# A change to a kernel

A Trainium2 kernel in raw Bass. Each change is traced through the code before it is run; then its result is given, and at the end why.

## The inputs

The reference program's inputs, by name, type and shape:

~~~text
x: float32 [12500, 64]
src: int32 [200000]
dst: int32 [200000]
edge_attr_2: float32 [200000, 2]
edge_type_8: int32 [200000]
L0_gnn_W1: float32 [9, 64, 64]
L0_gnn_root1: float32 [64, 64]
L0_gnn_b1: float32 [64]
L0_gnn_W2: float32 [9, 64, 64]
L0_gnn_root2: float32 [64, 64]
L0_gnn_b2: float32 [64]
L1_gnn_W1: float32 [8, 64, 64]
L1_gnn_root1: float32 [64, 64]
L1_gnn_b1: float32 [64]
L1_gnn_W2: float32 [8, 64, 64]
L1_gnn_root2: float32 [64, 64]
L1_gnn_b2: float32 [64]
~~~

## The kernel

This version passes the check below. Lines that stand in the diff are not repeated here, as marked.

~~~python
from contextlib import ExitStack
import concourse.bass as bass
from concourse import mybir
FP32 = mybir.dt.float32
INT32 = mybir.dt.int32
ALU = mybir.AluOpType
ACT = mybir.ActivationFunctionType
AX = mybir.AxisListType
NODES, EDGES, D = 12500, 200000, 64
P = 128
WINDOW = 128
ROWS = -(-NODES // P)
NODES_UP = ROWS * P
GROUP = 14
# ... lines 15 to 21 stand in the diff
LAYER_K = [SPLINE_K, SPLINE_K, RELATIONS, RELATIONS]
LAYERS = len(LAYER_K)
LAST_N = 1 << 17
MAX_PASSES = -(-(NODES + 1) // WINDOW)
PARTS = [(0, 24), (24, 48), (48, 72), (72, ROWS)]
LONGEST = max(b - a for a, b in PARTS)
BATCH = 8
BATCHES = -(-ROWS // BATCH)
EPS = 1e-5
MUL, ADD, SUB, MAX = ALU.mult, ALU.add, ALU.subtract, ALU.max
BANK = 512
SPLITS = {SPLINE_K: 2, RELATIONS: 1}
assert GROUPS % 2 == 0 and GROUP % CHUNK == 0
def gnn_kernel(nc, x, src, dst, attr, etype, weights, roots, biases, out):
    ctx = ExitStack()
    with ctx:
        def sb(name, shape, dt=FP32):
            return ctx.enter_context(nc.sbuf_tensor(name, shape, dt))
# ... lines 40 to 46 stand in the diff
        rel = sb("rel", [P, TILES])
        srcs = sb("srcs", [P, TILES + 2 * GROUP], INT32)
        relation = sb("relation", [P, TILES])
        rows = sb("rows", [P, 2, GROUP, D])
        index = sb("index", [P, 2, GROUP], INT32)
        coef = sb("coef", [P, GROUP, SPLINE_K])
        relq = sb("relq", [P, GROUP])
        S = sb("S", [P, GROUP, WINDOW])
        M = sb("M", [P, GROUP, SPLINE_K * D])
        A_sb = sb("A_sb", [P, SPLINE_K * D])
        AT_sb = sb("AT_sb", [P, 5, P])
        acc_in = sb("acc_in", [P, D])
        acc_sum = sb("acc_sum", [P, D])
        acc_init = sb("acc_init", [P, ROWS, D])
        flat = M[:, :, :].rearrange("p t n -> p (t n)")
        attr_sb = flat[:, 0:2 * TILES].rearrange("p (a t) -> p a t", a=2)
        etype_sb = flat[:, 2 * TILES:3 * TILES].bitcast(INT32)
        squares = [flat[:, 3 * TILES + i * LONGEST * D:3 * TILES + (i + 1) * LONGEST * D] for i in range(2)]
        dst_sb = acc_init[:, :, :].rearrange("p r f -> p (r f)")[:, 0:TILES].bitcast(INT32)
        hT_sb = sb("hT_sb", [P, 2, 4 * P])
        W_sb = [sb(f"W{l}", [P, 5, D]) for l in range(LAYERS)]
        root_sb = [sb(f"root{l}", [P, 2 * D]) for l in range(LAYERS)]
        bias_sb = [sb(f"bias{l}", [P, D]) for l in range(LAYERS)]
        ident = sb("ident", [P, P])
        node_i = sb("node_i", [P, WINDOW], INT32)
        node = sb("node", [P, WINDOW])
        eps = sb("eps", [P, 1])
        zeros = sb("zeros", [P, D])
        least = sb("least", [P, 2, GROUPS])
        ends = sb("ends", [GROUPS, 2])
        ends_wide = sb("ends_wide", [GROUPS, 2, P])
        ends_i = sb("ends_i", [1, 2, GROUPS], INT32)
        span = sb("span", [1, GROUPS])
        tab = sb("tab", [1, GROUPS, 2], INT32)
        mean = sb("mean", [P, ROWS])
        var = sb("var", [P, ROWS])
        std = sb("std", [P, ROWS])
        A = ctx.enter_context(nc.psum_tensor("A", [P, 2, 1024], FP32))
        AT = ctx.enter_context(nc.psum_tensor("AT", [P, 2, 512], FP32))
        O = ctx.enter_context(nc.psum_tensor("O", [P, 2, 512], FP32))
        s_x = [sem(f"s_x{i}") for i in range(len(PARTS))]
        s_acc_back = [sem(f"s_acc_back{i}") for i in range(len(PARTS))]
        s_edges = [sem(f"s_edges_{n}") for n in ("src", "dst", "attr", "type")]
        s_weights = sem("s_weights")
        s_root_zero = sem("s_root_zero")
        s_const = sem("s_const")
# ... lines 93 to 99 stand in the diff
        s_std = sem("s_std")
        s_h = sem("s_h")
        s_table = sem("s_table")
        s_finished = sem("s_finished")
        s_hT = sem("s_hT")
# ... lines 105 to 110 stand in the diff
        s_tab_ends = sem("s_tab_ends")
        s_tab_wide = sem("s_tab_wide")
        s_tab = sem("s_tab")
        s_index = sem("s_index")
        s_gathered = [[sem(f"s_gathered{a}_{c}") for c in range(CHUNKS)] for a in range(2)]
        s_rel = sem("s_rel")
        s_coef = sem("s_coef")
        s_vec_chunk = sem("s_vec_chunk")
        s_chunk_free = sem("s_chunk_free")
        s_A_sb = sem("s_A_sb")
        s_AT = sem("s_AT")
        s_AT_sb = sem("s_AT_sb")
        s_O = sem("s_O")
# ... lines 124 to 133 stand in the diff
            return reg
        @block.sync
        def _(eng):
            eng.dma_start(dst_sb, dst).then_inc(s_edges[1], 16)
            for i, (a, b) in enumerate(PARTS):
                eng.dma_start(xres[:, a:b, :], node_view(x, a, b)).then_inc(s_x[i], 16)
                if i == 0:
                    eng.dma_start(attr_sb, attr).then_inc(s_edges[2], 16)
            eng.dma_start(etype_sb, etype).then_inc(s_edges[3], 16)
            eng.dma_start(srcs[:, 0:TILES], src).then_inc(s_edges[0], 16)
            eng.dma_start(srcs[:, TILES:], src[:, 0:2 * GROUP]).then_inc(s_edges[0], 16)
            eng.dma_start(acc_in[:, :], x[0:P, :]).then_inc(s_acc_load, 16)
            passes = counter(eng, "sync_passes")
            first_row = counter(eng, "sync_first_row")
            stores = counter(eng, "sync_stores")
            sums = counter(eng, "sync_sums")
            for l in range(LAYERS):
                if l in table:
                    for i, (a, b) in enumerate(PARTS):
                        eng.wait_ge(s_h, len(PARTS) * (l // 2) + i + 1)
                        eng.dma_start(node_view(table[l], a, b), h[:, a:b, :]).then_inc(s_table, 16)
                eng.wait_ge(s_init, BATCHES * (l + 1))
                eng.dma_start(node_view(acc[l], 0, ROWS), acc_init[:, :, :]).then_inc(s_acc_init, 16)
                eng.dma_start(acc[l][NODES_UP:ACC_ROWS, :], zeros[:, :]).then_inc(s_acc_store, 16)
                eng.wait_ge(s_acc_init, 16 * (l + 1))
                if l == 0:
                    eng.wait_ge(s_tab, 1)
                with eng.Fori(0, GROUPS) as g:
                    start = eng.value_load(tab[0:1, bass.ds(g, 1), 0:1].rearrange("p a b -> p (a b)"),
                                           min_val=0, max_val=NODES)
                    count = eng.value_load(tab[0:1, bass.ds(g, 1), 1:2].rearrange("p a b -> p (a b)"),
                                           min_val=1, max_val=MAX_PASSES)
                    eng.reg_mov(first_row, start)
                    with eng.Fori(0, count):
                        n = eng.snap(passes, min_val=0, max_val=LAST_N)
                        window = acc[l][bass.ds(eng.snap(first_row, min_val=0, max_val=NODES), WINDOW), :]
                        eng.reg_mov(stores, n * 16 + 16 * (l + 1))
                        eng.reg_mov(sums, n + (l + 2))
                        eng.wait_ge(s_acc_store, stores)
                        eng.wait_ge(s_sum, sums)
                        eng.dma_start(acc_in[:, :], window).then_inc(s_acc_load, 16)
                        eng.wait_ge(s_sum, n + (l + 3))
                        eng.dma_start(window, acc_sum[:, :]).then_inc(s_acc_store, 16)
                        eng.reg_add(passes, passes, 1)
                        eng.reg_add(first_row, first_row, WINDOW)
                n = eng.snap(passes, min_val=0, max_val=LAST_N)
# ... lines 180 to 193 stand in the diff
            eng.wait_ge(s_pool, 1)
# ... lines 195 to 232 stand in the diff
            for l in range(LAYERS):
                full, rest = divmod(LAYER_K[l] * D, P)
                eng.dma_start(root_sb[l][0:D, 0:D], roots[l]).then_inc(s_weights, 16)
                eng.dma_start(root_sb[l][D:P, D:2 * D], roots[l]).then_inc(s_weights, 16)
                eng.dma_start(bias_sb[l][:, :], biases[l].rearrange("(a f) -> a f", a=1).to_broadcast([P, D]))\
                   .then_inc(s_weights, 16)
                eng.dma_start(W_sb[l][:, 0:full, :],
                              weights[l][0:full * P, :].rearrange("(c p) f -> p c f", p=P)).then_inc(s_weights, 16)
                if rest:
                    eng.dma_start(W_sb[l][0:rest, full, :], weights[l][full * P:, :]).then_inc(s_weights, 16)
            def norm(done):
                for i, (a, b) in enumerate(PARTS):
                    count = len(PARTS) * done + i
                    eng.wait_ge(s_centred, count + 1)
                    if count >= 2:
                        eng.wait_ge(s_var, count - 1)
                    eng.activation(squares[i % 2][:, 0:(b - a) * D], h[:, a:b, :].rearrange("p r f -> p (r f)"),
                                   ACT.Square).then_inc(s_squares, 1)
                    if i:
                        deviation(done, i - 1)
                deviation(done, len(PARTS) - 1)
            def deviation(done, i):
                a, b = PARTS[i]
                eng.wait_ge(s_var, len(PARTS) * done + i + 1)
                eng.activation(std[:, a:b], var[:, a:b], ACT.Sqrt, bias=eps[:, 0:1], scale=1.0 / D)                   .then_inc(s_std, 1)
            def evacuate_A(l, n):
                eng.wait_ge(s_chunk_free, n * CHUNKS + CHUNKS)
                eng.wait_ge(s_AT, n + (l + 1))
                banks, width = SPLITS[LAYER_K[l]], LAYER_K[l] * D
                eng.activation(A_sb[:, 0:width].rearrange("p (b n) -> p b n", b=banks),
                               A[:, bass.ds((n + 1) % 2, 1), 0:banks * BANK]
                               .rearrange("p a (b n) -> p (a b) n", b=banks)[:, :, 0:width // banks],
                               ACT.Copy).then_inc(s_A_sb, 1)
            def evacuate_AT(l, n):
                full, rest = divmod(LAYER_K[l] * D, P)
                eng.wait_ge(s_AT, n + (l + 2))
                eng.wait_ge(s_O, n + (l + 1))
                last = eng.activation(AT_sb[:, 0:full, :].rearrange("p c n -> p (c n)"),
                                      AT[:, 0, 0:full * P], ACT.Copy)
                if rest:
                    last = eng.activation(AT_sb[0:rest, full, :], AT[0:rest, 1, 0:P], ACT.Copy)
                last.then_inc(s_AT_sb, 1)
# ... lines 275 to 284 stand in the diff
                        eng.wait_ge(s_root, l * BATCHES + b - 1)
                    w = min(BATCH, ROWS - b * BATCH) * D
                    eng.activation(hT_sb[:, b % 2, 0:w], AT[:, b % 2, 0:w], ACT.Relu).then_inc(s_hT_sb, 1)
                if l == 0:
                    eng.wait_ge(s_tab, 1)
                with eng.Fori(0, GROUPS) as g:
                    count = eng.value_load(tab[0:1, bass.ds(g, 1), 1:2].rearrange("p a b -> p (a b)"),
                                           min_val=1, max_val=MAX_PASSES)
                    with eng.Fori(0, count):
                        n = eng.snap(passes, min_val=0, max_val=LAST_N)
                        evacuate_A(l, n)
                        evacuate_AT(l, n)
                        eng.reg_add(passes, passes, 1)
                n = eng.snap(passes, min_val=0, max_val=LAST_N)
                evacuate_A(l, n)
                evacuate_AT(l, n)
        @block.tensor
        def _(eng):
            eng.wait_ge(s_const, 2)
            eng.wait_ge(s_node, 1)
            def transpose_batch(l, b):
                part = next(i for i, (lo, hi) in enumerate(PARTS) if b * BATCH < hi)
                if l in table:
                    eng.wait_ge(s_h, len(PARTS) * (l // 2) + part + 1)
                else:
                    eng.wait_ge(s_acc_back[part], 16 * l)
                if b >= 2:
                    eng.wait_ge(s_hT_sb, l * BATCHES + b - 1)
                n = min(BATCH, ROWS - b * BATCH) // 2
                for t in range(n):
                    r = b * BATCH + 2 * t
                    last = eng.transpose(AT[:, b % 2, t * P:(t + 1) * P],
                                         h[:, r:r + 2, :].rearrange("p r f -> p (r f)"), ident[:, :])
                last.then_inc(s_hT, 1)
            def root_batch(l, b):
                eng.wait_ge(s_hT_sb, l * BATCHES + b + 1)
                if b >= 2:
                    eng.wait_ge(s_init, l * BATCHES + b - 1)
                n = min(BATCH, ROWS - b * BATCH) // 2
                for t in range(n):
                    last = eng.matmul(O[:, b % 2, t * 2 * D:(t + 1) * 2 * D], hT_sb[:, b % 2, t * P:(t + 1) * P],
                                      root_sb[l][:, :], start=True, stop=True)
                last.then_inc(s_root, 1)
            def group_tables():
                eng.wait_ge(s_tab_min, 1)
                for i in range(2):
                    last = eng.transpose(AT[0:GROUPS, 0, i * P:(i + 1) * P], least[:, i, :], ident[:, :])
                last.then_inc(s_tab_T, 1)
                eng.wait_ge(s_tab_ends, 1)
                for i in range(2):
                    last = eng.matmul(O[:, 0, i * P:i * P + GROUPS], ends_wide[:, i, :], ident[0:GROUPS, 0:GROUPS],
                                      start=True, stop=True)
                last.then_inc(s_tab_wide, 1)
            def transpose_A(l, n):
                full, rest = divmod(LAYER_K[l] * D, P)
                eng.wait_ge(s_A_sb, n + (l + 2))
                eng.wait_ge(s_AT_sb, n + (l + 1))
                for c in range(full):
                    last = eng.transpose(AT[:, 0, c * P:(c + 1) * P], A_sb[:, c * P:(c + 1) * P], ident[:, :])
                if rest:
                    last = eng.transpose(AT[0:rest, 1, 0:P], A_sb[:, full * P:full * P + rest], ident[:, :])
                last.then_inc(s_AT, 1)
            def project(l, n):
                full, rest = divmod(LAYER_K[l] * D, P)
                eng.wait_ge(s_AT_sb, n + (l + 2))
                eng.wait_ge(s_sum, n + (l + 1))
                for c in range(full):
                    last = eng.matmul(O[:, 0, 0:D], AT_sb[:, c, :], W_sb[l][:, c, :],
                                      start=(c == 0), stop=(c == full - 1 and not rest))
                if rest:
                    last = eng.matmul(O[:, 0, 0:D], AT_sb[0:rest, full, :], W_sb[l][0:rest, full, :],
                                      start=False, stop=True)
                last.then_inc(s_O, 1)
            passes = counter(eng, "tensor_passes")
            for l in range(LAYERS):
                if l == 0:
                    group_tables()
                    eng.wait_ge(s_tab, 1)
                    eng.wait_ge(s_weights, 16 * sum(4 + (k * D % P > 0) for k in LAYER_K))
                    eng.sem_inc(s_chunk_free, CHUNKS)
                    eng.sem_inc(s_AT, 1)
                    eng.sem_inc(s_O, 1)
                transpose_batch(l, 0)
                for b in range(BATCHES):
                    if b + 1 < BATCHES:
# ... lines 370 to 396 stand in the diff
        @block.vector
        def _(eng):
            steps = [0]
            def step(ins):
                steps[0] += 1
                ins.then_inc(s_v, 1)
            def settled():
                eng.wait_ge(s_v, steps[0])
            for l in range(LAYERS):
                step(eng.memset(root_sb[l][:, :], 0.0))
            settled()
            eng.memset(eps[:, :], EPS).then_inc(s_root_zero, 1)
            eng.memset(zeros[:, :], 0.0)
            eng.memset(A[:, :, :], 0.0).then_inc(s_node, 1)
            eng.wait_ge(s_const, 2)
# ... lines 412 to 419 stand in the diff
                        eng.wait_ge(s_x[i], 16)
                    else:
                        eng.wait_ge(s_acc_back[i], 16 * 2)
                        step(eng.scalar_tensor_tensor(out=xres[:, a:b, :], in0=h[:, a:b, :], scalar=0.0,
                                                      in1=xres[:, a:b, :], op0=MAX, op1=ADD))
# ... lines 425 to 434 stand in the diff
                        scaled(done, i - 2)
                variance(done, len(PARTS) - 1)
                scaled(done, len(PARTS) - 2)
                scaled(done, len(PARTS) - 1)
            def variance(done, i):
                a, b = PARTS[i]
                eng.wait_ge(s_squares, len(PARTS) * done + i + 1)
                eng.tensor_reduce(var[:, a:b], squares[i % 2][:, 0:(b - a) * D].rearrange("p (r f) -> p r f", f=D),
                                  AX.X, ADD).then_inc(s_var, 1)
            def scaled(done, i):
                a, b = PARTS[i]
                eng.wait_ge(s_std, len(PARTS) * done + i + 1)
                step(eng.reciprocal(std[:, a:b], std[:, a:b]))
                settled()
                eng.scalar_tensor_tensor(out=h[:, a:b, :], in0=h[:, a:b, :], scalar=0.0,
                                         in1=wide(std[:, a:b], D), op0=MAX, op1=MUL).then_inc(s_h, 1)
            def group_tables():
                eng.wait_ge(s_edges[1], 16)
                step(eng.tensor_copy(rel[:, :], dst_sb))
                settled()
                by_group = rel[:, :].rearrange("p (g t) -> p g t", t=GROUP)
                step(eng.tensor_reduce(least[:, 0, :], by_group, AX.X, ALU.min))
                eng.tensor_reduce(least[:, 1, :], by_group, AX.X, MAX).then_inc(s_tab_min, 1)
                eng.wait_ge(s_tab_T, 1)
                step(eng.tensor_reduce(ends[:, 0:1], AT[0:GROUPS, 0, 0:P], AX.X, ALU.min))
                step(eng.tensor_reduce(ends[:, 1:2], AT[0:GROUPS, 0, P:2 * P], AX.X, MAX))
                settled()
                eng.tensor_copy(ends_wide[:, :, :], ends[:, :].unsqueeze(2).to_broadcast([GROUPS, 2, P]))\
                   .then_inc(s_tab_ends, 1)
                eng.wait_ge(s_tab_wide, 1)
                step(eng.tensor_tensor(by_group, by_group,
                                       O[:, 0, 0:GROUPS].unsqueeze(2).to_broadcast([P, GROUPS, GROUP]), SUB))
                step(eng.tensor_copy(ends_i[0:1, :, :],
                                     O[0:1, 0, 0:2 * P].rearrange("p (a g) -> p a g", a=2)[:, :, 0:GROUPS]))
                settled()
                step(eng.tensor_tensor(ends_i[0:1, 1, :], ends_i[0:1, 1, :], ends_i[0:1, 0, :], SUB))
                step(eng.tensor_copy(tab[0:1, :, 0], ends_i[0:1, 0, :]))
                settled()
                step(eng.tensor_scalar(ends_i[0:1, 1, :], ends_i[0:1, 1, :], WINDOW.bit_length() - 1, None,
                                       ALU.arith_shift_right))
                settled()
                step(eng.tensor_scalar(span[0:1, :], ends_i[0:1, 1, :], 1.0, None, ADD))
                settled()
                eng.tensor_copy(tab[0:1, :, 1], span[0:1, :]).then_inc(s_tab, 1)
            def group_coef(l, tile0):
                if LAYER_K[l] == SPLINE_K:
                    return eng.tensor_tensor(
                        coef[:, :, :].rearrange("p t (i j) -> p t i j", j=3),
                        basis[:, 0, bass.ds(tile0, GROUP), :].unsqueeze(3).to_broadcast([P, GROUP, 3, 3]),
                        basis[:, 1, bass.ds(tile0, GROUP), :].unsqueeze(2).to_broadcast([P, GROUP, 3, 3]), MUL)
                return eng.tensor_tensor(
                    coef[:, :, 0:RELATIONS],
                    relation[:, bass.ds(tile0, GROUP)].unsqueeze(2).to_broadcast([P, GROUP, RELATIONS]),
                    node[:, 0:RELATIONS].unsqueeze(1).to_broadcast([P, GROUP, RELATIONS]), ALU.is_equal)
            def flush(l, n):
                eng.wait_ge(s_O, n + (l + 2))
                eng.wait_ge(s_acc_load, n * 16 + 16)
                eng.tensor_tensor(acc_sum[:, :], O[:, 0, 0:D], acc_in[:, :], ADD).then_inc(s_sum, 1)
            passes = counter(eng, "vector_passes")
            for l in range(LAYERS):
                if l == 0:
                    group_tables()
                    norm(0)
                    eng.wait_ge(s_edges[0], 32)
                    for side in range(2):
                        eng.tensor_copy(index[:, side, :], srcs[:, side * GROUP:(side + 1) * GROUP])\
                           .then_inc(s_index, 1)
                    eng.wait_ge(s_weights, 16 * sum(4 + (k * D % P > 0) for k in LAYER_K))
                if l == 2:
                    norm(1)
                if l:
                    eng.wait_ge(s_acc_init, 16 * l)
                for b in range(BATCHES):
                    eng.wait_ge(s_root, l * BATCHES + b + 1)
                    r0, r1 = b * BATCH, min(ROWS, (b + 1) * BATCH)
# ... lines 510 to 561 stand in the diff
    import concourse.bacc as bacc
    from concourse.bass_utils import run_bass_kernel_spmd
    def by_tile(a, fill):
# ... lines 565 to 572 stand in the diff
        "x": x,
        "src": by_tile(inputs["src"], 0),
        "dst": by_tile(inputs["dst"], NODES),
        "attr": np.ascontiguousarray(np.moveaxis(by_tile(inputs["edge_attr_2"], 0), 2, 1)),
        "etype": by_tile(inputs["edge_type_8"], 0),
    }
    for part in ("L0", "L1"):
        for n in ("1", "2"):
            w = np.asarray(inputs[f"{part}_gnn_W{n}"])
            arrays[f"W_{part}_{n}"] = np.ascontiguousarray(w.reshape(-1, D))
            arrays[f"root_{part}_{n}"] = np.ascontiguousarray(inputs[f"{part}_gnn_root{n}"])
            arrays[f"b_{part}_{n}"] = np.ascontiguousarray(inputs[f"{part}_gnn_b{n}"])
# ... lines 585 to 591 stand in the diff
               [aps["b_" + s] for s in layers], out)
    got = run_bass_kernel_spmd(nc, [arrays], core_ids=[0])
    return got.results[0]["out"][:NODES]
~~~

## The check

Each version is built for the chip and then run in the instruction-level simulator with its race detector on. The run must end, and the outputs must be finite and agree with the reference within bounds. A version can fail by a data race, a semaphore race, a deadlock, NaN or inf, wrong values, a read of memory that it has not written, or a refusal by the build. The simulator fills memory that was never written with NaN and refuses most reads of bytes that still belong to an earlier tile.

## Change 1, to the kernel above

~~~diff
--- before.py
+++ after.py
@@ -15,7 +15,8 @@
 CHUNK = 2
 CHUNKS = GROUP // CHUNK
 GROUPS = -(-EDGES // (P * GROUP))
-PAIRS = GROUPS // 2
+PAIRS = GROUPS // 2 - 1
+TAIL = -(-EDGES // P) - (GROUPS - 1) * GROUP
 TILES = GROUPS * GROUP
 ACC_ROWS = NODES_UP + WINDOW
 SPLINE_K, RELATIONS = 9, 8
@@ -40,7 +41,8 @@
         def sem(name):
             return ctx.enter_context(nc.semaphore(name))
         table = {l: nc.dram_tensor(f"table{l}", (NODES_UP, D), FP32, kind="Internal").ap() for l in (0, 2)}
-        acc = [nc.dram_tensor(f"acc{l}", (ACC_ROWS, D), FP32, kind="Internal").ap() for l in range(LAYERS)]
+        acc = [nc.dram_tensor(f"acc{l}", (ACC_ROWS, D), FP32, kind="Internal").ap() for l in range(LAYERS - 1)]
+        acc.append(out)
         xres = sb("xres", [P, ROWS, D])
         h = sb("h", [P, ROWS, D])
         basis = sb("basis", [P, 2, TILES, 3])
@@ -93,7 +95,10 @@
         s_pool = sem("s_pool")
         s_node = sem("s_node")
         s_v = sem("s_v")
+        s_basis_square = sem("s_basis_square")
+        s_basis_linear = sem("s_basis_linear")
         s_basis = sem("s_basis")
+        s_mean = sem("s_mean")
         s_centred = sem("s_centred")
         s_squares = sem("s_squares")
         s_var = sem("s_var")
@@ -105,6 +110,7 @@
         s_hT_sb = sem("s_hT_sb")
         s_root = sem("s_root")
         s_init = sem("s_init")
+        s_init_bias = sem("s_init_bias")
         s_acc_init = sem("s_acc_init")
         s_tab_min = sem("s_tab_min")
         s_tab_T = sem("s_tab_T")
@@ -124,10 +130,20 @@
         s_sum = sem("s_sum")
         s_acc_load = sem("s_acc_load")
         s_acc_store = sem("s_acc_store")
-        s_out = sem("s_out")
         block = ctx.enter_context(nc.Block())
         def node_view(dram, a, b):
             return dram[0:NODES_UP, :].rearrange("(p r) f -> p r f", r=ROWS)[:, a:b, :]
+        def wide(v, n):
+            return v.unsqueeze(2).to_broadcast([P, v.shape[1], n])
+        def tiles_of(c, last):
+            return range(c * CHUNK, min((c + 1) * CHUNK, TAIL if last else GROUP))
+        def chunks_of(last):
+            return -(-TAIL // CHUNK) if last else CHUNKS
+        def chunk_steps(c, last):
+            return CHUNKS - c if c == chunks_of(last) - 1 else 1
+        def gathered(l, side, c, pair, last=False):
+            per_layer = PAIRS * CHUNK + len(tiles_of(c, side == 1))
+            return pair * (16 * CHUNK) + 16 * (l * per_layer + len(tiles_of(c, last)))
         def counter(eng, name):
             reg = eng.alloc_register(name)
             eng.reg_mov(reg, 0)
@@ -180,14 +196,12 @@
                 eng.reg_mov(stores, n * 16 + 16 * (l + 1))
                 eng.wait_ge(s_acc_store, stores)
                 eng.sem_inc(s_finished, 1)
+                if l == LAYERS - 1:
+                    break
                 eng.wait_ge(s_table, 16 * len(PARTS) * (l // 2 + 1))
                 eng.wait_ge(s_root, BATCHES * (l + 1))
                 for i, (a, b) in enumerate(PARTS):
                     eng.dma_start(h[:, a:b, :], node_view(acc[l], a, b)).then_inc(s_acc_back[i], 16)
-            for i, (a, b) in enumerate(PARTS):
-                eng.wait_ge(s_h, 2 * len(PARTS) + i + 1)
-                eng.dma_start(node_view(out, a, b), h[:, a:b, :]).then_inc(s_out, 16)
-            eng.wait_ge(s_out, 16 * len(PARTS))
         @block.gpsimd
         def _(eng):
             eng.memset(ident[:, :], 0.0).then_inc(s_pool, 1)
@@ -195,38 +209,41 @@
             eng.affine_select(out=ident[:, :], in_=ident[:, :], compare_op=ALU.not_equal, fill=1.0,
                               base=0, pattern=[[-1, P]], channel_multiplier=1).then_inc(s_const, 1)
             eng.iota(node_i[:, :], pattern=[[1, WINDOW]], base=0, channel_multiplier=0).then_inc(s_const, 1)
-            b0, b1, b2 = (basis[:, :, :, i] for i in range(3))
-            eng.wait_ge(s_edges[2], 16)
-            eng.tensor_scalar(b0, attr_sb, 0.5, None, MUL).then_inc(s_pool, 1)
-            eng.tensor_tensor(b1, attr_sb, attr_sb, MUL).then_inc(s_pool, 1)
-            eng.wait_ge(s_pool, 3)
-            eng.tensor_tensor(b2, b0, attr_sb, MUL).then_inc(s_pool, 1)
-            eng.tensor_tensor(b1, attr_sb, b1, SUB).then_inc(s_pool, 1)
-            eng.wait_ge(s_pool, 5)
-            eng.tensor_tensor(b0, b2, attr_sb, SUB).then_inc(s_pool, 1)
-            eng.tensor_scalar(b1, b1, 0.5, None, ADD).then_inc(s_basis, 1)
-            eng.wait_ge(s_pool, 6)
-            eng.tensor_scalar(b0, b0, 0.5, None, ADD).then_inc(s_basis, 1)
-            eng.wait_ge(s_edges[3], 16)
-            eng.tensor_copy(relation[:, :], etype_sb).then_inc(s_basis, 1)
+            eng.wait_ge(s_basis_square, 2)
+            eng.tensor_tensor(basis[:, :, :, 1], attr_sb, basis[:, :, :, 1], SUB).then_inc(s_basis_linear, 1)
+            eng.tensor_tensor(basis[:, :, :, 0], basis[:, :, :, 2], attr_sb, SUB).then_inc(s_basis_linear, 1)
             groups = counter(eng, "gpsimd_groups")
             for l in range(LAYERS):
+                if l == 2:
+                    for i, (a, b) in enumerate(PARTS):
+                        eng.wait_ge(s_mean, i + 1)
+                        eng.tensor_tensor(h[:, a:b, :], xres[:, a:b, :], wide(mean[:, a:b], D), SUB)\
+                           .then_inc(s_centred, 1)
                 if l in table:
                     source = table[l]
                     eng.wait_ge(s_table, 16 * len(PARTS) * (l // 2 + 1))
                 else:
                     source = acc[l - 1]
                     eng.wait_ge(s_finished, l)
-                with eng.Fori(0, PAIRS):
-                    for side in range(2):
+                def gather(side, number=None, last=False):
+                    if number is None:
                         group = eng.snap(groups, min_val=0, max_val=LAYERS * GROUPS)
                         eng.wait_ge(s_index, group + 1)
                         eng.reg_add(groups, groups, 1)
-                        for t in range(GROUP):
+                    else:
+                        eng.wait_ge(s_index, number + 1)
+                    for c in range(chunks_of(last)):
+                        for t in tiles_of(c, last):
                             eng.indirect_dma_start(
                                 rows[:, side, t, :], None, source,
                                 bass.IndirectOffsetOnAxis(ap=index[:, side, t:t + 1], axis=0),
-                            ).then_inc(s_gathered[side][t // CHUNK], 16)
+                            ).then_inc(s_gathered[side][c], 16)
+                with eng.Fori(0, PAIRS):
+                    gather(0)
+                    gather(1)
+                gather(0, (l + 1) * GROUPS - 2)
+                gather(1, (l + 1) * GROUPS - 1, last=True)
+                eng.reg_add(groups, groups, 2)
         @block.scalar
         def _(eng):
             eng.wait_ge(s_root_zero, 1)
@@ -275,10 +292,19 @@
             eng.wait_ge(s_node, 1)
             eng.sem_inc(s_A_sb, 1)
             eng.sem_inc(s_AT_sb, 1)
+            eng.wait_ge(s_edges[2], 16)
+            eng.activation(basis[:, :, :, 1], attr_sb, ACT.Square).then_inc(s_basis_square, 1)
+            eng.wait_ge(s_basis_square, 1)
+            eng.activation(basis[:, :, :, 2], basis[:, :, :, 1], ACT.Copy, scale=0.5).then_inc(s_basis_square, 1)
             passes = counter(eng, "scalar_passes")
             for l in range(LAYERS):
                 if l in table:
                     norm(l // 2)
+                if l == 0:
+                    eng.wait_ge(s_basis_linear, 2)
+                    eng.activation(basis[:, :, :, 0:2], basis[:, :, :, 0:2], ACT.Copy, bias=0.5).then_inc(s_basis, 1)
+                    eng.wait_ge(s_edges[3], 16)
+                    eng.activation(relation[:, :], etype_sb, ACT.Copy).then_inc(s_basis, 1)
                 for b in range(BATCHES):
                     eng.wait_ge(s_hT, l * BATCHES + b + 1)
                     if b >= 2:
@@ -370,27 +396,30 @@
                         transpose_batch(l, b + 1)
                     root_batch(l, b)
                 banks, width = SPLITS[LAYER_K[l]], LAYER_K[l] * D // SPLITS[LAYER_K[l]]
-                with eng.Fori(0, GROUPS) as g:
+                def group(g, last=False):
                     count = eng.value_load(tab[0:1, bass.ds(g, 1), 1:2].rearrange("p a b -> p (a b)"),
                                            min_val=1, max_val=MAX_PASSES)
                     with eng.Fori(0, count):
                         n = eng.snap(passes, min_val=0, max_val=LAST_N)
                         buf = eng.snap(n % 2, min_val=0, max_val=1)
                         eng.wait_ge(s_A_sb, n + (l + 1))
-                        for c in range(CHUNKS):
-                            eng.wait_ge(s_vec_chunk, n * CHUNKS + (c + 1))
-                            for t in range(c * CHUNK, (c + 1) * CHUNK):
+                        for c in range(chunks_of(last)):
+                            eng.wait_ge(s_vec_chunk, n * CHUNKS + (c + chunk_steps(c, last)))
+                            for t in tiles_of(c, last):
                                 for i in range(banks):
-                                    last = eng.matmul(A[:, bass.ds(buf, 1), i * BANK:i * BANK + width]
+                                    done = eng.matmul(A[:, bass.ds(buf, 1), i * BANK:i * BANK + width]
                                                       .rearrange("p a n -> p (a n)"),
                                                       S[:, t, :], M[:, t, i * width:(i + 1) * width],
-                                                      start=(t == 0), stop=(t == GROUP - 1))
-                            last.then_inc(s_chunk_free, 1)
+                                                      start=(t == 0), stop=(t == (TAIL if last else GROUP) - 1))
+                            done.then_inc(s_chunk_free, chunk_steps(c, last))
                             if c == 1:
                                 transpose_A(l, n)
                             if c == 3:
                                 project(l, n)
                         eng.reg_add(passes, passes, 1)
+                with eng.Fori(0, GROUPS - 1) as g:
+                    group(g)
+                group(GROUPS - 1, last=True)
                 n = eng.snap(passes, min_val=0, max_val=LAST_N)
                 transpose_A(l, n)
                 project(l, n)
@@ -412,8 +441,6 @@
             step(eng.tensor_copy(node[:, :], node_i[:, :]))
             eng.sem_inc(s_sum, 1)
             eng.sem_inc(s_rel, 1)
-            def wide(v, n):
-                return v.unsqueeze(2).to_broadcast([P, v.shape[1], n])
             def norm(done):
                 for i, (a, b) in enumerate(PARTS):
                     if not done:
@@ -425,10 +452,13 @@
                     settled()
                     step(eng.tensor_reduce(mean[:, a:b], xres[:, a:b, :], AX.X, ADD))
                     settled()
-                    step(eng.tensor_scalar(mean[:, a:b], mean[:, a:b], 1.0 / D, None, MUL))
-                    settled()
-                    eng.tensor_tensor(h[:, a:b, :], xres[:, a:b, :], wide(mean[:, a:b], D), SUB)\
-                       .then_inc(s_centred, 1)
+                    if done:
+                        eng.tensor_scalar(mean[:, a:b], mean[:, a:b], 1.0 / D, None, MUL).then_inc(s_mean, 1)
+                    else:
+                        step(eng.tensor_scalar(mean[:, a:b], mean[:, a:b], 1.0 / D, None, MUL))
+                        settled()
+                        eng.tensor_tensor(h[:, a:b, :], xres[:, a:b, :], wide(mean[:, a:b], D), SUB)\
+                           .then_inc(s_centred, 1)
                     if i:
                         variance(done, i - 1)
                     if i > 1:
@@ -510,52 +540,57 @@
                     eng.tensor_tensor(acc_init[:, r0:r1, :],
                                       O[:, b % 2, 0:(r1 - r0) * D].rearrange("p (r f) -> p r f", f=D),
                                       bias_sb[l][:, :].unsqueeze(1).to_broadcast([P, r1 - r0, D]), ADD)\
-                       .then_inc(s_init, 1)
+                       .then_inc(s_init_bias if l == LAYERS - 1 else s_init, 1)
+                    if l == LAYERS - 1:
+                        eng.wait_ge(s_init_bias, b + 1)
+                        eng.tensor_tensor(acc_init[:, r0:r1, :], acc_init[:, r0:r1, :], xres[:, r0:r1, :], ADD)\
+                           .then_inc(s_init, 1)
                 if l == 0:
-                    eng.wait_ge(s_basis, 3)
+                    eng.wait_ge(s_basis, 2)
                 ks = LAYER_K[l]
+                def group(g, side, pair, last=False):
+                    count = eng.value_load(tab[0:1, bass.ds(g, 1), 1:2].rearrange("p a b -> p (a b)"),
+                                           min_val=1, max_val=MAX_PASSES)
+                    tile0 = g * GROUP if isinstance(g, int) else eng.snap(g * GROUP, min_val=0, max_val=TILES - GROUP)
+                    n = eng.snap(passes, min_val=0, max_val=LAST_N)
+                    eng.wait_ge(s_rel, n + g + (l * GROUPS + 1))
+                    eng.tensor_copy(relq[:, :], rel[:, bass.ds(tile0, GROUP)]).then_inc(s_rel, 1)
+                    group_coef(l, tile0).then_inc(s_coef, 1)
+                    with eng.Fori(0, count):
+                        n = eng.snap(passes, min_val=0, max_val=LAST_N)
+                        eng.wait_ge(s_rel, n + g + (l * GROUPS + 2))
+                        eng.wait_ge(s_coef, g + (l * GROUPS + 1))
+                        for c in range(chunks_of(last)):
+                            tiles = tiles_of(c, last)
+                            t0, t1 = tiles[0], tiles[-1] + 1
+                            eng.wait_ge(s_chunk_free, n * CHUNKS + (c + 1))
+                            eng.tensor_tensor(S[:, t0:t1, :],
+                                              node[:, :].unsqueeze(1).to_broadcast([P, t1 - t0, WINDOW]),
+                                              relq[:, t0:t1].unsqueeze(2).to_broadcast([P, t1 - t0, WINDOW]),
+                                              ALU.is_equal)
+                            eng.wait_ge(s_gathered[side][c], gathered(l, side, c, pair, last))
+                            for t in tiles:
+                                done = eng.scalar_tensor_tensor(
+                                    out=M[:, t, 0:ks * D].rearrange("p (k f) -> p k f", f=D),
+                                    in0=rows[:, side, t:t + 1, :].to_broadcast([P, ks, D]), scalar=0.0,
+                                    in1=coef[:, t, 0:ks].unsqueeze(2).to_broadcast([P, ks, D]),
+                                    op0=MAX, op1=MUL)
+                            done.then_inc(s_vec_chunk, chunk_steps(c, last))
+                        flush(l, n)
+                        eng.wait_ge(s_vec_chunk, n * CHUNKS + CHUNKS)
+                        eng.tensor_scalar(relq[:, :], relq[:, :], float(WINDOW), None, SUB).then_inc(s_rel, 1)
+                        eng.reg_add(passes, passes, 1)
+                    n = eng.snap(passes, min_val=0, max_val=LAST_N)
+                    eng.wait_ge(s_vec_chunk, n * CHUNKS)
+                    eng.tensor_copy(index[:, side, :], srcs[:, bass.ds(tile0 + 2 * GROUP, GROUP)])\
+                       .then_inc(s_index, 1)
                 with eng.Fori(0, PAIRS) as pair:
                     for side in range(2):
-                        g = eng.snap(pair * 2 + side, min_val=0, max_val=GROUPS - 1)
-                        count = eng.value_load(tab[0:1, bass.ds(g, 1), 1:2].rearrange("p a b -> p (a b)"),
-                                               min_val=1, max_val=MAX_PASSES)
-                        tile0 = eng.snap(g * GROUP, min_val=0, max_val=TILES - GROUP)
-                        n = eng.snap(passes, min_val=0, max_val=LAST_N)
-                        eng.wait_ge(s_rel, n + g + (l * GROUPS + 1))
-                        eng.tensor_copy(relq[:, :], rel[:, bass.ds(tile0, GROUP)]).then_inc(s_rel, 1)
-                        group_coef(l, tile0).then_inc(s_coef, 1)
-                        with eng.Fori(0, count):
-                            n = eng.snap(passes, min_val=0, max_val=LAST_N)
-                            eng.wait_ge(s_rel, n + g + (l * GROUPS + 2))
-                            eng.wait_ge(s_coef, g + (l * GROUPS + 1))
-                            for c in range(CHUNKS):
-                                t0, t1 = c * CHUNK, (c + 1) * CHUNK
-                                eng.wait_ge(s_chunk_free, n * CHUNKS + (c + 1))
-                                eng.tensor_tensor(S[:, t0:t1, :],
-                                                  node[:, :].unsqueeze(1).to_broadcast([P, CHUNK, WINDOW]),
-                                                  relq[:, t0:t1].unsqueeze(2).to_broadcast([P, CHUNK, WINDOW]),
-                                                  ALU.is_equal)
-                                eng.wait_ge(s_gathered[side][c], pair * (16 * CHUNK) + 16 * CHUNK * (l * PAIRS + 1))
-                                for t in range(t0, t1):
-                                    last = eng.scalar_tensor_tensor(
-                                        out=M[:, t, 0:ks * D].rearrange("p (k f) -> p k f", f=D),
-                                        in0=rows[:, side, t:t + 1, :].to_broadcast([P, ks, D]), scalar=0.0,
-                                        in1=coef[:, t, 0:ks].unsqueeze(2).to_broadcast([P, ks, D]),
-                                        op0=MAX, op1=MUL)
-                                last.then_inc(s_vec_chunk, 1)
-                            flush(l, n)
-                            eng.wait_ge(s_vec_chunk, n * CHUNKS + CHUNKS)
-                            eng.tensor_scalar(relq[:, :], relq[:, :], float(WINDOW), None, SUB).then_inc(s_rel, 1)
-                            eng.reg_add(passes, passes, 1)
-                        n = eng.snap(passes, min_val=0, max_val=LAST_N)
-                        eng.wait_ge(s_vec_chunk, n * CHUNKS)
-                        eng.tensor_copy(index[:, side, :], srcs[:, bass.ds(tile0 + 2 * GROUP, GROUP)])\
-                           .then_inc(s_index, 1)
+                        group(eng.snap(pair * 2 + side, min_val=0, max_val=GROUPS - 3), side, pair)
+                group(GROUPS - 2, 0, PAIRS)
+                group(GROUPS - 1, 1, PAIRS, last=True)
                 n = eng.snap(passes, min_val=0, max_val=LAST_N)
                 flush(l, n)
-            for i, (a, b) in enumerate(PARTS):
-                eng.wait_ge(s_acc_back[i], 16 * LAYERS)
-                eng.tensor_tensor(h[:, a:b, :], xres[:, a:b, :], h[:, a:b, :], ADD).then_inc(s_h, 1)
     return nc
 def kernel(**inputs):
     import numpy as np
@@ -565,8 +600,7 @@
         a = np.asarray(a)
         up = np.full((TILES * P,) + a.shape[1:], fill, a.dtype)
         up[:EDGES] = a
-        up = up.reshape((GROUPS, P, GROUP) + a.shape[1:])
-        return np.ascontiguousarray(np.moveaxis(up, 1, 0)).reshape((P, TILES) + a.shape[1:])
+        return np.ascontiguousarray(np.moveaxis(up.reshape((TILES, P) + a.shape[1:]), 1, 0))
     x = np.zeros((NODES_UP, D), np.asarray(inputs["x"]).dtype)
     x[:NODES] = inputs["x"]
     arrays = {
@@ -585,7 +619,7 @@
     nc = bacc.Bacc("TRN2", target_bir_lowering=False, num_devices=1)
     aps = {name: nc.dram_tensor(name, a.shape, mybir.dt.from_np(a.dtype), kind="ExternalInput").ap()
            for name, a in arrays.items()}
-    out = nc.dram_tensor("out", (NODES_UP, D), FP32, kind="ExternalOutput").ap()
+    out = nc.dram_tensor("out", (ACC_ROWS, D), FP32, kind="ExternalOutput").ap()
     layers = [f"{part}_{n}" for part in ("L0", "L1") for n in ("1", "2")]
     gnn_kernel(nc, aps["x"], aps["src"], aps["dst"], aps["attr"], aps["etype"],
                [aps["W_" + s] for s in layers], [aps["root_" + s] for s in layers],
~~~

### Trace

1. The diff, in order.
 - Constants: PAIRS and the new TAIL.
 - `acc[3]` becomes `out`.
 - New semaphores s_basis_square, s_basis_linear, s_mean and s_init_bias; s_out goes.
 - Helpers: `wide` moves up; `tiles_of`, `chunks_of`, `chunk_steps` and `gathered` are new.
 - Sync: `break` after layer 3, and the final stores go.
 - GpSimd: the basis work shrinks to two subtractions, centring for norm(1) moves here, and gathers split into a pair loop plus two static groups.
 - Scalar: squares, halving, +0.5 and the relation copy.
 - Tensor: `group`, with a short last group.
 - Vector: s_mean branch, residual added into acc_init, s_basis wait of 2, `group` function.
 - Host: tile-major `by_tile`; `out` has ACC_ROWS rows.

2. Constants. 128*14 = 1792 and 200000/1792 rounds up to GROUPS = 112, so PAIRS = 55 and TILES = 1568. TAIL = 1563 - 111*14 = 9. For the last group, `chunks_of` = 5. Chunks 0..3 hold two tiles and chunk 4 holds tile 8. `chunk_steps(4, True)` = 7 - 4 = 3, otherwise 1, so each pass still adds 7.

3. Host layout. Element (p, t) is now edge t*128+p. Group g still covers edges 1792g to 1792g+1791, so the minima and maxima in the table do not move. src, dst, attr and etype share the permutation. Real edges end in tile 1562 = 111*14+8, the ninth tile of group 111. The dropped tiles 9..13 hold only fill, so no real edge is lost.

4. Chunk semaphores. Does a short pass upset the counts? Tensor waits `n * CHUNKS + (c + chunk_steps(c, last))`: 7n+1 to 7n+4, then 7n+7. Vector adds 1,1,1,1,3, which meets each. s_chunk_free starts at 7 by `sem_inc`. Vector at pass n, chunk 4 waits for 7n+5; a full pass before it reaches that when chunk 4 is free, a short one jumps to 7n+7. After a short pass, chunk 5 waits for 7(n+1)+6, already reached, and its tiles were last used earlier. `evacuate_A` waits 7n+7, the end of pass n-1. Matmuls complete in program order, as the Trainium skill's TensorE page states, so the increment on tile 8's matmul covers the rest.

5. Accumulation in A. `start=(t == 0)` and stop at t == 8 on the last group. Both banks of A[buf] get a fresh start each pass. transpose_A at c==1 and project at c==3 still occur among five chunks. S and M tiles 9..13 are neither written nor read.

6. Is an increment of 3 legal on an engine instruction? The Trainium skill's overview lists compute semaphores as incrementing by 1, in a line on usage, and shows no refusal of a larger immediate. The printed code already adds 7 through `sem_inc`, although that is a separate instruction. This stays a small residual risk.

7. Gather counts. Side 0 gathers 55*2+2 = 112 tiles per chunk per layer. Side 1 gathers 112 for c<4, 111 for c=4, and 110 for c=5,6, since range(10,9) is empty. `per_layer` uses `side == 1`, giving the same totals. Layer 0, pair 0: wait 32. Pair 54: 1728+32 = 1760. Group 111, chunk 4: 55*32+16 = 1776 = 16*111. Layer 1, pair 0, side 1, chunk 4: 1776+32, exactly two more. Every wait equals the whole sum issued on that semaphore, so completions of a later gather cannot stand in for an earlier one.

8. Index reuse. Vector starts with two s_index increments, then one per group. Gather 0 waits 1; gather 109 waits 110; the static ones wait 111 and 112; `reg_add(groups, groups, 2)` makes 112, so layer 1 begins at 113. Group 111 copies srcs from 1554+28 = 1582 to 1596 = TILES+28, inside the allocation and filled by the second src load. Overwriting index[:,1] is safe because vector waited for all five issued chunks. Rows are refilled only after `wait_ge(s_vec_chunk, n * CHUNKS)` and the index copy.

9. Basis values and order. Scalar writes a² to slot 1, waits 1, and writes 0.5a² to slot 2. GpSimd waits 2, then slot 1 = a - a² and slot 0 = 0.5a² - a. Scalar waits s_basis_linear 2 and adds 0.5 to slots 0:2. The results match the removed arithmetic. GpSimd reads only attr and Scalar's output, so its two instructions do not depend on one another. Scale and bias are ACTIVATE operands, as the Trainium skill's ScalarE page states.

10. Is attr_sb or etype_sb overwritten early, since both sit in M? They take floats 0..4703 per partition; squares run 4704..8031, within 8064, so norm(0) is disjoint. Vector writes M after s_basis 2. The second increment follows the etype read, and the first follows GpSimd's attr reads through s_basis_linear. Closed.

11. Start-up cycle? Scalar's square needs only attr's DMA; GpSimd then subtracts; Scalar meanwhile runs norm(0), which needs vector centring. Vector's group_tables needs Tensor, which waits on s_const and s_node only. Scalar waits for s_basis_linear after norm(0). No cycle.

12. norm(1) centring. Vector waits acc_back 32, updates xres, settles, reduces, settles, scales mean and increments s_mean. GpSimd waits i+1, reads xres and mean, writes h. Could h still have readers? Tensor's layer 1 reads precede s_root, which sync awaited before reloading h; Vector's own read of h was settled. s_centred holds 4 from norm(0), and GpSimd raises it to 5..8, as Scalar's `count + 1` expects. variance(i-1) needs only s_mean i, already sent, so no stall. `scaled` touches h after s_centred, s_squares, s_var and s_std in chain.

13. Residual and output. In layer 3 vector writes acc_init from O, waits s_init_bias b+1, adds xres, increments s_init. xres is final after norm(1). s_init rises by one per batch, so root_batch and sync's BATCHES*(l+1) hold. `out` now has 12672 rows: 12544 from acc_init and 128 from zeros, both written before window reads, which s_acc_init and s_acc_store guard. Largest window ends at 12500+128 = 12628 if it starts at the table's maximum.

14. Ending. For l == 3 sync waits for stores n*16+64, every window store plus four zero stores, then breaks. The removed h load had its only readers in the removed vector tail. s_acc_back waits that remain go up to 16*3, posted by layers 0..2.

15. Weighing. The riskiest new access is GpSimd's centring write to h, closed by `eng.wait_ge(s_mean, i + 1)`. The short tail group balances in every count. Only the increment of 3 leaves doubt at the build. The forecast is a pass.

Verdict before the run: it passes the check (chance of passing: 83 in 100).

### Result

The version passed the check.

## Why change 1 passed

A near version deadlocked:

~~~text
DeadlockException: Deadlock detected!
simulate(): machine quiescent with 5 timeline(s) still parked — deadlock:
  The program has branches, so an instruction said to be still to come may never run.
  Core 0: DVE is stuck at I-3252 (RegisterMove, just before kernel.py:552): s_basis (Sem120) is 2 and must be >= 3. Everything found on this core that adds to it has run; ACT I-1207 (Activation, kernel.py:307) is the last in program order.
[cut]
~~~

From that version to this one:

~~~diff
--- before.py
+++ after.py
@@ -547,5 +547,5 @@
                            .then_inc(s_init, 1)
                 if l == 0:
-                    eng.wait_ge(s_basis, 3)
+                    eng.wait_ge(s_basis, 2)
                 ks = LAYER_K[l]
                 def group(g, side, pair, last=False):
~~~

The place that the near version breaks is the count on `s_basis`. In the kernel before the change three GpSimd instructions posted it: the two `+ 0.5` steps and the relation copy. That matched `eng.wait_ge(s_basis, 3)`.

The change moves the work to ScalarE. One activation now adds 0.5 to both slots, `basis[:, :, :, 0:2]`, and a second copies `etype_sb` into `relation`. Each adds 1, inside `if l == 0`, so the semaphore ends at 2 for the whole run.

The rule comes from the code: a wait must not exceed the sum of all increments that can reach its semaphore. `eng.wait_ge(s_basis, 2)` equals that sum. VectorE therefore passes only after both activations, and with them the last reads of `attr_sb` and `etype_sb`, which lie inside `M`.

The near version kept 3. Its message shows this directly: DVE is stuck because `s_basis (Sem120) is 2 and must be >= 3`, and everything found that adds to it has run. The last such instruction, ACT I-1207, is likely the relation copy. The other parked timelines are cut from the message; they likely wait on VectorE's group work. The differing line alone separates the two runs.

The trace in hindsight. The forecast was right. Step 10 decided it: it names both increments and what each one covers.

Step 5 is false in "Both banks of A[buf] get a fresh start each pass": layers 2 and 3 use `SPLITS[RELATIONS]` = 1, so one bank.

Step 11 is false in "waits on s_const and s_node only": Tensor's `group_tables` also waits `s_tab_min` and `s_tab_ends`, both posted by VectorE. It is also false in "needs only attr's DMA": ScalarE first waits `s_root_zero` and `s_node`.

Step 12 is false in "needs only s_mean i": ScalarE's square of that part also waits `eng.wait_ge(s_var, count - 1)`. VectorE's earlier variances post that count, so the step's conclusion of no stall holds.

The result settles step 6 for the build and simulator: an increment of 3 is accepted. The Trainium skill's overview gives 1 for compute semaphores; a chip run of it is not run.

To carry over. When producer instructions move to another engine and are merged, recount every increment left on their semaphore and compare the total with each wait, as with `s_basis` falling from three to two.
